# A change to a kernel

A Trainium2 kernel in Tile. Each change is traced through the code before it is run; then its result is given, and at the end why.

## The reference

~~~python
import numpy as np
import jax
import jax.numpy as jnp
def _softmax(x, axis=-1):
    return jax.nn.softmax(x, axis=axis)
def _gelu(x):
    return jax.nn.gelu(x, approximate=True)
def _silu(x):
    return jax.nn.silu(x)
def _sigmoid(x):
    return jax.nn.sigmoid(x)
def _layernorm(x, axis=-1, eps=1e-05):
    m = jnp.mean(x, axis=axis, keepdims=True)
    v = jnp.var(x, axis=axis, keepdims=True)
    return (x - m) / jnp.sqrt(v + eps)
def _scatter_add(tgt, idx, src, axis=0):
    return tgt.at[idx].add(src)
def _segment_sum(src, seg, n):
    return jax.ops.segment_sum(src, seg, n)
kernel_name = 'mk_prb_d1_jaxref_r4_9d34b8'
def setup_inputs(seed: int=0):
    np.random.seed(seed)
    _w = jnp.asarray
    def _L0_attn_setup():
        import jax, jax.numpy as jnp
        import numpy as np
        B, L, C, H, W = (4, 1024, 256, 16, 128)
        D = C // H
        STRIDE = W // 2
        def _local_attention(x, w_qkv, b_qkv, w_out, b_out):
            b, l, c = x.shape
            pad = -l % W
            x = jnp.pad(x, ((0, 0), (0, pad), (0, 0)))
            lp = l + pad
            qkv = (x @ w_qkv + b_qkv).reshape(b, lp, 3, H, D).transpose(2, 0, 3, 1, 4)
            q, k, v = (qkv[0], qkv[1], qkv[2])
            nw = (lp - W) // STRIDE + 1
            idx = jnp.arange(nw)[:, None] * STRIDE + jnp.arange(W)[None, :]
            qw = q[:, :, idx, :]
            kw = k[:, :, idx, :]
            vw = v[:, :, idx, :]
            scores = jnp.einsum('bhnqd,bhnkd->bhnqk', qw, kw) / jnp.sqrt(jnp.float32(D))
            probs = jax.nn.softmax(scores, axis=-1)
            ow = jnp.einsum('bhnqk,bhnkd->bhnqd', probs, vw)
            o = ow.transpose(0, 2, 3, 1, 4).reshape(b, nw * W, c)
            o = o @ w_out + b_out
            return o[:, :l, :]
        key = jax.random.key(seed)
        k0, k1, k2 = jax.random.split(key, 3)
        s = 0.02
        return {'x': jax.random.normal(k0, (B, L, C), jnp.float32), 'w_qkv': jax.random.normal(k1, (C, 3 * C), jnp.float32) * s, 'b_qkv': jnp.zeros((3 * C,), jnp.float32), 'w_out': jax.random.normal(k2, (C, C), jnp.float32) * s, 'b_out': jnp.zeros((C,), jnp.float32)}
    _L0_attn_in = _L0_attn_setup()
    def _L0_ffn_setup():
        import jax, jax.numpy as jnp
        import numpy as np
        TOP_K = 2
        key = jax.random.key(seed)
        k1, k2, k3, k4 = jax.random.split(key, 4)
        B, T, D, H, E = (2, 512, 256, 512, 8)
        x = jax.random.normal(k1, (B, T, D), dtype=jnp.float32)
        w12 = jax.random.normal(k2, (E, 2 * H, D), dtype=jnp.float32) * D ** (-0.5)
        w3 = jax.random.normal(k3, (E, D, H), dtype=jnp.float32) * H ** (-0.5)
        gate_w = jax.random.normal(k4, (E, D), dtype=jnp.float32) * D ** (-0.5)
        return {'x': x, 'w12': w12, 'w3': w3, 'gate_w': gate_w}
    _L0_ffn_in = _L0_ffn_setup()
    _d = {'L0_attn_x': _L0_attn_in['x'], 'L0_attn_w_qkv': _L0_attn_in['w_qkv'], 'L0_attn_b_qkv': _L0_attn_in['b_qkv'], 'L0_attn_w_out': _L0_attn_in['w_out'], 'L0_attn_b_out': _L0_attn_in['b_out'], 'L0_ffn_w12': _L0_ffn_in['w12'], 'L0_ffn_w3': _L0_ffn_in['w3'], 'L0_ffn_gate_w': _L0_ffn_in['gate_w']}
    _x0 = _d['L0_attn_x']
    _d['L0_attn_x'] = jax.random.normal(jax.random.fold_in(jax.random.key(seed), 1), (8, 512, 256), dtype=_x0.dtype)
    del _x0
    return _d
def reference(L0_attn_x, L0_attn_w_qkv, L0_attn_b_qkv, L0_attn_w_out, L0_attn_b_out, L0_ffn_w12, L0_ffn_w3, L0_ffn_gate_w):
    def _L0_attn_ref(x, w_qkv, b_qkv, w_out, b_out):
        import jax, jax.numpy as jnp
        import numpy as np
        B, L, C, H, W = (4, 1024, 256, 16, 128)
        D = C // H
        STRIDE = W // 2
        def _local_attention(x, w_qkv, b_qkv, w_out, b_out):
            b, l, c = x.shape
            pad = -l % W
            x = jnp.pad(x, ((0, 0), (0, pad), (0, 0)))
            lp = l + pad
            qkv = (x @ w_qkv + b_qkv).reshape(b, lp, 3, H, D).transpose(2, 0, 3, 1, 4)
            q, k, v = (qkv[0], qkv[1], qkv[2])
            nw = (lp - W) // STRIDE + 1
            idx = jnp.arange(nw)[:, None] * STRIDE + jnp.arange(W)[None, :]
            qw = q[:, :, idx, :]
            kw = k[:, :, idx, :]
            vw = v[:, :, idx, :]
            scores = jnp.einsum('bhnqd,bhnkd->bhnqk', qw, kw) / jnp.sqrt(jnp.float32(D))
            probs = jax.nn.softmax(scores, axis=-1)
            ow = jnp.einsum('bhnqk,bhnkd->bhnqd', probs, vw)
            o = ow.transpose(0, 2, 3, 1, 4).reshape(b, nw * W, c)
            o = o @ w_out + b_out
            return o[:, :l, :]
        return _local_attention(x, w_qkv, b_qkv, w_out, b_out)
    def _L0_ffn_ref(x, w12, w3, gate_w):
        import jax, jax.numpy as jnp
        import numpy as np
        TOP_K = 2
        E = gate_w.shape[0]
        H = w3.shape[-1]
        scores = jnp.einsum('btd,ed->bte', x, gate_w)
        topk_scores, topk_idx = jax.lax.top_k(scores, TOP_K)
        topk_probs = jax.nn.softmax(topk_scores, axis=-1)
        total_probs = jnp.sum(jax.nn.one_hot(topk_idx, E, dtype=topk_probs.dtype) * topk_probs[..., None], axis=-2)
        h12 = jnp.einsum('btd,ehd->bteh', x, w12)
        h1, h2 = (h12[..., :H], h12[..., H:])
        hidden = jax.nn.silu(h1) * h2
        expert_out = jnp.einsum('bteh,edh->bted', hidden, w3)
        y = jnp.sum(total_probs[..., None] * expert_out, axis=-2)
        return y
    x = L0_attn_x
    xn = _layernorm(x, axis=-1)
    x = x + _L0_attn_ref(xn, L0_attn_w_qkv, L0_attn_b_qkv, L0_attn_w_out, L0_attn_b_out) + _L0_ffn_ref(xn, L0_ffn_w12, L0_ffn_w3, L0_ffn_gate_w)
    return x
_drawn_inputs = setup_inputs
def setup_inputs(seed=0):
    import zlib
    import numpy as np
    out = dict(_drawn_inputs(seed))
    spreads = {'L0_attn_b_qkv': (0.0, 0.285), 'L0_attn_b_out': (0.0, 0.1)}
    factors = {'L0_attn_w_qkv': 7.014}
    for name, (base, spread) in spreads.items():
        noise = np.random.default_rng([zlib.crc32(name.encode()), seed]).standard_normal(out[name].shape)
        drawn = base * np.exp(spread * noise) if base else spread * noise
        out[name] = jnp.asarray(drawn.astype(out[name].dtype))
    for name, factor in factors.items():
        out[name] = (out[name] * factor).astype(out[name].dtype)
    return out
~~~

## The kernel

This version passes the check below.

~~~python
from contextlib import ExitStack
import concourse.bass as bass
import concourse.tile as tile
from concourse import mybir
from concourse.masks import make_identity
from concourse._compat import with_exitstack
F32 = mybir.dt.float32
I32 = mybir.dt.int32
AF = mybir.ActivationFunctionType
ALU = mybir.AluOpType
AX = mybir.AxisListType
PSUM = bass.MemoryType.PSUM
DRAM = bass.MemoryType.DRAM
PE = mybir.EngineType.PE
SP = mybir.EngineType.SP
P = 128
B, L, C = 8, 512, 256
HEADS, D = 16, 16
W, STRIDE = 128, 64
NWIN = L // W
LQ = (NWIN - 1) * STRIDE + W
E, FF = 8, 512
KC = C // P
FC = FF // P
NT = L // P
HP = 32
NJ = P // HP
NG = HEADS // NJ
VW = 18
NPAIR = HEADS // 2
VBUFS = 2
EPS = 1e-5
MASKED = -1e38
TT = B * NT
SLOTS = 2 * TT + E - 1
W3AT = KC * 2 * FF
EW = W3AT + FC * C
ROW = C + 4
GROUPS = ((0, 2), (2, 5), (5, 8))
TG = 3 * NT
SCAN = 8
REGION = B * L + P
SPARE = E * REGION
BEYOND = 1e6
FIRST = -(-(2 * GROUPS[0][1] * L - E * (P - 1)) // P)
EARLY = 24
BESIDE = 30
LATE = 20
TILE_US = 5.5
AHEAD = 12
SENDS = 6
@with_exitstack
def tile_attn_moe_block(
    ctx: ExitStack,
    tc: tile.TileContext,
    x: bass.AP,
    w_qk: bass.AP,
    b_qk: bass.AP,
    w_v: bass.AP,
    b_v: bass.AP,
    w_out: bass.AP,
    b_out: bass.AP,
    w12t: bass.AP,
    w3t: bass.AP,
    gate_wt: bass.AP,
    out: bass.AP,
):
    nc = tc.nc
    const = ctx.enter_context(tc.tile_pool(name="const", bufs=1))
    res = ctx.enter_context(tc.tile_pool(name="res", bufs=1))
    small = ctx.enter_context(tc.tile_pool(name="small", bufs=2))
    k5 = ctx.enter_context(tc.tile_pool(name="k5", bufs=5))
    we = ctx.enter_context(tc.tile_pool(name="we", bufs=3))
    k2 = ctx.enter_context(tc.tile_pool(name="k2", bufs=12))
    k1 = ctx.enter_context(tc.tile_pool(name="k1", bufs=12))
    ps_s = ctx.enter_context(tc.tile_pool(name="ps_s", bufs=4, space=PSUM))
    ps_h = ctx.enter_context(tc.tile_pool(name="ps_h", bufs=2, space=PSUM))
    ps_m = ctx.enter_context(tc.tile_pool(name="ps_m", bufs=1, space=PSUM))
    ps_t = ctx.enter_context(tc.tile_pool(name="ps_t", bufs=1, space=PSUM))
    dram = ctx.enter_context(tc.tile_pool(name="dram", bufs=1, space=DRAM))
    xg = dram.tile([SPARE + P, ROW], F32, name="xg")
    acc = dram.tile([(TT + 1) * P, C], F32, name="acc")
    row_all = res.tile([P, TT, ROW], F32, name="row_all")
    xnT = [res.tile([P, KC, L], F32, tag=f"xnT{b}", name=f"xnT{b}") for b in range(B)]
    def load(b, t0, t1):
        nc.sync.dma_start(
            out=row_all[:, b * NT + t0 : b * NT + t1, :C],
            in_=x[b, t0 * P : t1 * P].rearrange("(t p) c -> p t c", p=P),
        )
    for b in range(2):
        for t in range(0, NT, 2):
            load(b, t, t + 2)
    wqk = const.tile([P, KC, 2, NG, P], F32, name="wqk")
    nc.sync.dma_start(out=wqk, in_=w_qk.rearrange("(k p) s g m -> p k s g m", p=P))
    for b in range(2, B):
        load(b, 0, NT)
    wv_in = k5.tile([P, KC, HEADS, VW], F32, tag="k5", name="wv_in")
    nc.sync.dma_start(
        out=wv_in.rearrange("p k h d -> p k (h d)"),
        in_=w_v.rearrange("(k p) m -> p k m", p=P),
    )
    gw = const.tile([P, KC, P], F32, name="gw")
    nc.gpsimd.memset(gw, 0.0)
    nc.scalar.dma_start(
        out=gw[:, :, :E], in_=gate_wt.rearrange("(k p) e -> p k e", p=P)
    )
    bqk = const.tile([P, 2 * NG], F32, name="bqk")
    nc.scalar.dma_start(out=bqk, in_=b_qk)
    bv_in = k5.tile([P, HEADS * VW], F32, tag="k5", name="bv_in")
    nc.sync.dma_start(out=bv_in, in_=b_v.partition_broadcast(P))
    wo = const.tile([P, KC, C], F32, name="wo")
    for c in range(NG):
        nc.sync.dma_start(
            out=wo[c * HP : (c + 1) * HP],
            in_=w_out.rearrange("(c k r) m -> c r k m", c=NG, k=KC)[c],
        )
    bo = const.tile([P, C], F32, name="bo")
    nc.sync.dma_start(out=bo, in_=b_out.partition_broadcast(P))
    nc.sync.dma_start(
        out=acc[: TT * P].rearrange("(p r) c -> p (r c)", p=P),
        in_=x.rearrange("b (q r) c -> (b q) (r c)", q=P // B),
    )
    ident = const.tile([P, P], F32, name="ident")
    make_identity(nc, ident)
    none = const.tile([P, ROW], F32, name="none")
    nc.gpsimd.memset(none, 0.0)
    nc.gpsimd.iota(
        none[:, C : C + 1].bitcast(I32), pattern=[[0, 1]], base=TT * P, channel_multiplier=1
    )
    nc.sync.dma_start(out=xg[SPARE:], in_=none)
    nc.sync.dma_start(out=acc[TT * P :], in_=none[:, :C])
    nc.gpsimd.iota(
        row_all[:, :, C : C + 1].bitcast(I32),
        pattern=[[P, TT], [0, 1]],
        base=0,
        channel_multiplier=1,
    )
    order = const.tile([P, E], F32, name="order")
    for e in range(E):
        nc.gpsimd.memset(order[:, e : e + 1], float(e - E))
    region = const.tile([P, E], F32, name="region")
    for e in range(E):
        nc.gpsimd.memset(region[:, e : e + 1], float(e * REGION))
    afteri = const.tile([P, E], I32, name="afteri")
    nc.gpsimd.iota(afteri, pattern=[[REGION, E]], base=0, channel_multiplier=1)
    after = const.tile([P, E], F32, name="after")
    nc.gpsimd.tensor_copy(after, afteri)
    ones = const.tile([P, P], F32, name="ones")
    nc.gpsimd.memset(ones, 1.0)
    earlier = const.tile([P, P], F32, name="earlier")
    nc.gpsimd.affine_select(
        out=earlier,
        in_=ones,
        compare_op=ALU.is_gt,
        fill=0.0,
        base=0,
        pattern=[[1, P]],
        channel_multiplier=-1,
    )
    counti = const.tile([P, SLOTS], I32, name="counti")
    nc.gpsimd.iota(counti, pattern=[[1, SLOTS]], base=0, channel_multiplier=0)
    count = const.tile([P, SLOTS], F32, name="count")
    nc.gpsimd.tensor_copy(count, counti)
    scan = []
    for i in range(2):
        t = const.tile([P, SCAN + 1 + TG, E], F32, tag=f"scan{i}", name=f"scan{i}")
        nc.gpsimd.memset(t[:, : SCAN + 1, :], 0.0)
        scan.append(t)
    tiles = []
    shift = const.tile([P, E], F32, name="shift")
    nc.gpsimd.memset(shift, BEYOND)
    for i in range(2):
        t = const.tile([P, E + E], F32, tag=f"tiles{i}", name=f"tiles{i}")
        nc.gpsimd.memset(t[:, :E], 0.0)
        tiles.append(t)
    mpads = []
    for i in range(2):
        mpad = const.tile([P, NG, P], F32, tag=f"mpad{i}", name=f"mpad{i}")
        nc.gpsimd.memset(mpad, 0.0)
        mpads.append(mpad)
    vs = []
    for i in range(VBUFS):
        v = const.tile([P, NPAIR, 2 * HP], F32, tag=f"v{i}", name=f"v{i}")
        nc.gpsimd.memset(v, 0.0)
        vs.append(v)
    half = const.tile([P, 2 * HP], F32, name="half")
    nc.gpsimd.memset(half, 0.0)
    nc.gpsimd.memset(half[:, :D], 1.0)
    nc.gpsimd.memset(half[:, HP + D :], 1.0)
    wv = const.tile([P, KC, HEADS, D], F32, name="wv")
    nc.gpsimd.tensor_copy(wv, wv_in[:, :, :, :D])
    bv = small.tile([P, KC, NG, 2 * D], F32, tag="bv", name="bv", bufs=1)
    bv_heads = bv_in.rearrange("p (c k s d) -> p k c s d", c=NG, k=KC, s=2)
    for k in range(KC):
        nc.gpsimd.tensor_copy(
            bv[:, k].rearrange("p c (s d) -> p c s d", s=2), bv_heads[:, k, :, :, :D]
        )
    sides = ps_t.tile([P, 2, C], F32, tag="t", name="sides")
    def pass_bias():
        pb = ps_h.tile([P, 512], F32, tag="h", name="pb")
        for k in range(KC):
            nc.tensor.transpose(
                pb[:, k * P : (k + 1) * P], bv[:, k].rearrange("p c d -> p (c d)"), ident
            )
        bvs = small.tile([P, KC * P], F32, tag="bvs", name="bvs", bufs=1)
        nc.vector.tensor_copy(bvs, pb[:, : KC * P])
        pb = ps_h.tile([P, 512], F32, tag="h", name="pb")
        for k in range(KC):
            nc.tensor.matmul(
                pb[:, :C],
                bvs[:, k * P : (k + 1) * P],
                wo[:, k, :],
                start=(k == 0),
                stop=(k == KC - 1),
            )
        nc.vector.tensor_tensor(bo, pb[:, :C], bo, ALU.add)
    eps = const.tile([P, 1], F32, name="eps")
    nc.gpsimd.memset(eps, EPS)
    norms = []
    def measure(b):
        xn = row_all[:, b * NT : (b + 1) * NT, :C]
        mv = small.tile([P, NT, 2], F32, tag="mv", name="mv")
        for t in range(NT):
            st = small.tile([P, 6], F32, tag="st", name="st")
            nc.vector.bn_stats(st, xn[:, t, :])
            nc.vector.bn_aggr(mv[:, t, :], st)
        rstd = const.tile([P, NT], F32, tag=f"rstd{b}", name=f"rstd{b}")
        nc.scalar.activation(rstd, mv[:, :, 1], AF.Sqrt, bias=eps)
        nc.vector.reciprocal(rstd, rstd)
        off = const.tile([P, NT], F32, tag=f"off{b}", name=f"off{b}")
        nc.vector.scalar_tensor_tensor(
            off, mv[:, :, 0], -1.0, rstd, ALU.mult, ALU.mult
        )
        norms.append((rstd, off))
    def turn_tokens(b):
        xn = row_all[:, b * NT : (b + 1) * NT, :C]
        rstd, off = norms[b]
        for t in range(NT):
            if t % 2 or b < B // 2:
                nc.scalar.activation(
                    xn[:, t, :],
                    xn[:, t, :],
                    AF.Identity,
                    bias=off[:, t : t + 1],
                    scale=rstd[:, t : t + 1],
                )
            else:
                nc.vector.tensor_scalar(
                    xn[:, t, :],
                    xn[:, t, :],
                    rstd[:, t : t + 1],
                    off[:, t : t + 1],
                    ALU.mult,
                    ALU.add,
                )
        for k in range(KC):
            pt = ps_s.tile([P, L], F32, tag="s", name="pt")
            for t in range(NT):
                nc.tensor.transpose(
                    pt[:, t * P : (t + 1) * P], xn[:, t, k * P : (k + 1) * P], ident
                )
            if k % 2:
                nc.vector.tensor_copy(xnT[b][:, k, :], pt)
            else:
                nc.scalar.copy(xnT[b][:, k, :], pt)
    def gate(b):
        scores = ps_s.tile([P, NT, P], F32, tag="s", name="scores")
        for t in range(NT):
            for k in range(KC):
                nc.tensor.matmul(
                    scores[:, t, :],
                    xnT[b][:, k, t * P : (t + 1) * P],
                    gw[:, k, :],
                    start=(k == 0),
                    stop=(k == KC - 1),
                )
        return scores[:, :, :E]
    def desk(t, name):
        return small.tile([P, TG + 1, E], F32, tag=name, name=name)[:, :t, :]
    def row(t, name, dtype=F32):
        return small.tile([P, TG], dtype, tag=name, name=name)[:, :t]
    def over_e(t):
        return t.unsqueeze(2).to_broadcast([P, t.shape[-1], E])
    def part(n, name):
        return (
            const.tile([P, n], I32, name=f"expert_{name}"),
            const.tile([P, n], I32, name=f"begin_{name}"),
            const.tile([P, n], F32, name=f"less_{name}"),
        )
    early, later = part(FIRST, "early"), part(SLOTS - FIRST, "later")
    def entry(i):
        return (early, i) if i < FIRST else (later, i - FIRST)
    def choose(group, scores):
        t0, t = group[0] * NT, (group[1] - group[0]) * NT
        order_b = order.unsqueeze(1).to_broadcast([P, t, E])
        s, hit, one1, rest, one2, both = (
            desk(t, n) for n in ("s", "hit", "one1", "rest", "one2", "both")
        )
        m1, m2, first = row(t, "m1"), row(t, "m2"), row(t, "first")
        rows = row_all[:, t0 : t0 + t, :]
        def first_best(sc, m, one, first):
            nc.vector.tensor_reduce(m, sc, AX.X, ALU.max)
            nc.vector.tensor_tensor(hit, sc, over_e(m), ALU.is_ge)
            nc.vector.tensor_tensor(hit, hit, order_b, ALU.mult)
            nc.vector.tensor_reduce(first, hit, AX.X, ALU.min)
            nc.vector.tensor_tensor(one, order_b, over_e(first), ALU.is_equal)
        for i, part in enumerate(scores):
            nc.vector.tensor_copy(s[:, i * NT : (i + 1) * NT, :], part)
        first_best(s, m1, one1, rows[:, :, C + 1])
        nc.vector.scalar_tensor_tensor(rest, one1, MASKED, s, ALU.mult, ALU.add)
        first_best(rest, m2, one2, first)
        nc.vector.tensor_tensor(both, one1, one2, ALU.add)
        nc.vector.tensor_copy(scan[0][:, SCAN + 1 : SCAN + 1 + t, :], both)
        step, a = 1, 0
        while step <= t:
            nc.vector.tensor_tensor(
                scan[1 - a][:, SCAN : SCAN + 1 + t, :],
                scan[a][:, SCAN : SCAN + 1 + t, :],
                scan[a][:, SCAN - step : SCAN + 1 + t - step, :],
                ALU.add,
            )
            step, a = 2 * step, 1 - a
        before = desk(t + 1, "before")
        nc.vector.tensor_copy(before, scan[a][:, SCAN : SCAN + 1 + t, :])
        nc.vector.tensor_copy(scan[0][:, SCAN, :], before[:, t, :])
        nc.vector.tensor_tensor(m1, m1, m2, ALU.subtract)
        nc.scalar.activation(rows[:, :, C + 2], m1, AF.Tanh, scale=0.5)
        nc.vector.tensor_scalar(
            rows[:, :, C + 3], rows[:, :, C + 2], -0.5, 0.5, ALU.mult, ALU.add
        )
        return t0, t, one1, one2, both, before
    def place(t0, t, one1, one2, both, before):
        pr = bank("rank")[:, : t * E]
        nc.tensor.matmul(
            pr,
            ones,
            before[:, :t, :].rearrange("p t e -> p (t e)"),
            start=True,
            stop=False,
        )
        nc.tensor.matmul(
            pr, earlier, both.rearrange("p t e -> p (t e)"), start=False, stop=True
        )
        slot = desk(t, "slot")
        nc.vector.tensor_tensor(
            slot,
            pr.rearrange("p (t e) -> p t e", e=E),
            region.unsqueeze(1).to_broadcast([P, t, E]),
            ALU.add,
        )
        found = []
        for i, one in enumerate((one1, one2)):
            at, ix = row(t, "at"), row(t, f"ix{i}", I32)
            nc.vector.tensor_tensor(one, one, slot, ALU.mult)
            nc.vector.tensor_reduce(at, one, AX.X, ALU.add)
            nc.vector.tensor_copy(ix, at)
            found.append(ix)
        return t0, t, found
    def running(held):
        nc.vector.tensor_copy(tiles[0][:, E:], held)
        step, i = 1, 0
        while step < E:
            nc.vector.tensor_tensor(
                tiles[1 - i][:, E:],
                tiles[i][:, E:],
                tiles[i][:, E - step : 2 * E - step],
                ALU.add,
            )
            step, i = 2 * step, 1 - i
        return tiles[i][:, E:]
    def table(n, part, held, taken):
        expert, begin, less = part
        nc.vector.tensor_scalar(
            shift[:, : E - 1], held[:, : E - 1], float(-P), float(REGION), ALU.mult, ALU.add
        )
        if taken is not None:
            skip = small.tile([P, E], F32, tag="skip", name="skip", bufs=1)
            nc.vector.tensor_tensor(
                skip[:, : E - 1], taken[:, 1:], taken[:, : E - 1], ALU.subtract
            )
            nc.vector.scalar_tensor_tensor(
                shift[:, : E - 1],
                skip[:, : E - 1],
                float(P),
                shift[:, : E - 1],
                ALU.mult,
                ALU.add,
            )
        upto = running(held)
        past = small.tile([P, SLOTS, E], F32, tag="past", name="past", bufs=1)[:, :n, :]
        nc.vector.tensor_tensor(
            past,
            count[:, :n].unsqueeze(2).to_broadcast([P, n, E]),
            upto.unsqueeze(1).to_broadcast([P, n, E]),
            ALU.is_ge,
        )
        nc.vector.tensor_reduce(less, past[:, :, : E - 1], AX.X, ALU.add)
        nc.vector.tensor_copy(expert, less)
        nc.vector.tensor_scalar(less, less, float(-E), None, ALU.add)
        nc.vector.tensor_tensor(
            past, past, shift.unsqueeze(1).to_broadcast([P, n, E]), ALU.mult
        )
        to = small.tile([P, SLOTS], F32, tag="to", name="to", bufs=1)[:, :n]
        nc.vector.tensor_reduce(to, past, AX.X, ALU.add)
        nc.vector.scalar_tensor_tensor(to, count[:, :n], float(P), to, ALU.mult, ALU.add)
        if taken is not None:
            begun = small.tile([P, 1], F32, tag="begun", name="begun", bufs=1)
            nc.vector.tensor_scalar(begun, taken[:, :1], float(P), None, ALU.mult)
            nc.vector.tensor_scalar(to, to, begun, None, ALU.add)
        nc.vector.tensor_scalar(begin, to, float(SPARE), None, ALU.min)
    used = const.tile([P, 1 + E], F32, name="used")
    nc.gpsimd.memset(used, 0.0)
    whole = const.tile([P, E], F32, name="whole")
    def totals(before, t):
        total = bank("total")[:, :E]
        nc.tensor.matmul(total, ones, before[:, t, :], start=True, stop=True)
        return total
    def fill(total, most, off):
        full = small.tile([P, E, TT], F32, tag="full", name="full", bufs=1)[:, :, :most]
        rows = small.tile([P, E], F32, tag="rows", name="rows", bufs=1)
        nc.vector.tensor_scalar(rows, total, off, None, ALU.add)
        nc.vector.scalar_tensor_tensor(
            full,
            count[:, :most].unsqueeze(1).to_broadcast([P, E, most]),
            float(P),
            rows.unsqueeze(2).to_broadcast([P, E, most]),
            ALU.mult,
            ALU.is_lt,
        )
        held = small.tile([P, E], F32, tag="held", name="held", bufs=1)
        nc.vector.tensor_reduce(held, full, AX.X, ALU.add)
        return held
    def first_tiles(before, t):
        held = fill(totals(before, t), t, float(1 - P))
        table(FIRST, early, held, None)
        nc.vector.tensor_scalar(used[:, 1:], running(held), float(FIRST), None, ALU.min)
        nc.vector.tensor_tensor(whole, used[:, 1:], used[:, :E], ALU.subtract)
    def other_tiles(before, t):
        total = totals(before, t)
        beyond = small.tile([P, E], F32, tag="beyond", name="beyond", bufs=1)
        beyond_i = small.tile([P, E], I32, tag="beyond_i", name="beyond_i", bufs=1)
        nc.vector.tensor_tensor(beyond, total, after, ALU.add)
        nc.vector.tensor_copy(beyond_i, beyond)
        held = fill(total, TT, 0.0)
        nc.vector.tensor_tensor(held, held, whole, ALU.subtract)
        table(SLOTS - FIRST, later, held, whole)
        return beyond_i
    sent = []
    def send(rows, ix):
        i = nc.gpsimd.indirect_dma_start(
            out=xg,
            out_offset=bass.IndirectOffsetOnAxis(ap=ix, axis=0),
            in_=rows,
            in_offset=None,
        )
        if sent:
            tc.declare_no_dep(i.ins, group="sent", reason="no two rows go to one place")
        tc.add_to_no_dep_group("sent", i.ins)
        sent.append(i)
    def rows_of(t0, t, found):
        return [
            (row_all[:, t0 + i, :], ix[:, i : i + 1]) for i in range(t) for ix in found
        ]
    banks = [(ps_m, "m"), (ps_h, "h"), (ps_h, "h")]
    def bank(name):
        banks.append(banks.pop(0))
        pool, tag = banks[-1]
        return pool.tile([P, 512], F32, tag=tag, name=name)
    def attention(b):
        qT = k5.tile([P, NG, LQ], F32, tag="k5", name=f"qT{b}")
        kT = k5.tile([P, NG, LQ], F32, tag="k5", name=f"kT{b}")
        for g in range(NG):
            for side, dst in ((0, qT), (1, kT)):
                pq = bank("pq")
                for k in range(KC):
                    nc.tensor.matmul(
                        pq[:, :LQ],
                        wqk[:, k, side, g, :],
                        xnT[b][:, k, :LQ],
                        start=(k == 0),
                        stop=(k == KC - 1),
                    )
                bias = bqk[:, side * NG + g : side * NG + g + 1]
                if side == 0:
                    nc.vector.tensor_scalar(
                        dst[:, g, :], pq[:, :LQ], bias, D**-0.5, ALU.add, ALU.mult
                    )
                else:
                    nc.scalar.activation(
                        dst[:, g, :], pq[:, :LQ], AF.Identity, bias=bias
                    )
                yield
        for n in range(NWIN):
            yield from window(b, n, qT, kT)
    def window(b, n, qT, kT):
        w0 = n * STRIDE
        pv = bank("pval")
        for k in range(KC):
            nc.tensor.matmul(
                pv[:, :C],
                xnT[b][:, k, w0 : w0 + W],
                wv[:, k].rearrange("p h d -> p (h d)"),
                start=(k == 0),
                stop=(k == KC - 1),
            )
        v = vs[b % VBUFS]
        nc.scalar.copy(
            v.rearrange("p a (u d) -> p a u d", d=D)[:, :, ::3, :],
            pv[:, :C].rearrange("p (a u d) -> p a u d", a=NPAIR, d=D),
        )
        mpad = mpads[b % 2]
        scs = [ps_s.tile([P, NG, W], F32, tag="s", name=f"sc{j}") for j in range(NJ)]
        for g in range(NG):
            for j in range(NJ):
                rows = slice(j * HP, (j + 1) * HP)
                nc.tensor.matmul(
                    scs[j][:, g, :],
                    qT[rows, g, w0 : w0 + W],
                    kT[rows, g, w0 : w0 + W],
                    start=True,
                    stop=True,
                )
        for j in range(NJ):
            nc.vector.tensor_reduce(
                mpad[:, :, j * HP + D], scs[j], AX.X, ALU.max, negate=True
            )
        yield
        pm = bank("pm")
        for g in range(NG):
            nc.tensor.transpose(pm[:, g * P : (g + 1) * P], mpad[:, g, :], ident)
        qa = k2.tile([P, NG, W], F32, tag="k2", name="qa")
        nc.vector.tensor_tensor(
            qa, pm.rearrange("p (g q) -> p g q", g=NG), qT[:, :, w0 : w0 + W], ALU.add
        )
        yield
        sts = [ps_s.tile([P, NG, W], F32, tag="s", name=f"scT{j}") for j in range(NJ)]
        for g in range(NG):
            for j in range(NJ):
                rows = slice(j * HP, (j + 1) * HP)
                nc.tensor.matmul(
                    sts[j][:, g, :],
                    kT[rows, g, w0 : w0 + W],
                    qa[rows, g, :],
                    start=True,
                    stop=True,
                )
        prs = []
        for j in range(NJ):
            pr = k2.tile([P, NG, W], F32, tag="k2", name="pr")
            nc.scalar.activation(pr, sts[j], AF.Exp)
            prs.append(pr)
        yield
        po = ps_s.tile([P, 2, KC, W], F32, tag="s", name="po")
        for j in range(NJ):
            k, side = divmod(j, 2)
            half_ = slice(side * HP, (side + 1) * HP)
            for i, of in enumerate((lambda g: v[:, g * KC + k, half_], lambda g: half[:, half_])):
                for g in range(NG):
                    nc.tensor.matmul(
                        po[g * HP : (g + 1) * HP, i, k, :],
                        of(g),
                        prs[j][:, g, :],
                        start=(j == 0 and i == 0),
                        stop=(j == NJ - 1 and i == 1),
                        skip_group_check=True,
                    )
        oT = k1.tile([P, KC, W], F32, tag="k1", name="oT")
        nc.vector.reciprocal(oT, po[:, 1])
        nc.vector.tensor_tensor(oT, po[:, 0], oT, ALU.mult)
        yield
        pp = bank("pp")
        for k in range(KC):
            nc.tensor.matmul(
                pp[:, :C], oT[:, k, :], wo[:, k, :], start=(k == 0), stop=(k == KC - 1)
            )
        nc.vector.tensor_tensor(row_all[:, b * NT + n, :C], pp[:, :C], bo, ALU.add)
        yield
    def in_turn(gens):
        live, gens = [], list(gens)
        while gens or live:
            while gens and len(live) < 2:
                live.append(gens.pop(0))
            for g in list(live):
                if next(g, live) is live:
                    live.remove(g)
                else:
                    yield
    def fetch(i):
        g = k1.tile([P, ROW], F32, tag="k1", name="xgt")
        (_, begin, _), k = entry(i)
        at = nc.values_load(
            begin[0:1, k : k + 1],
            engines=(SP,),
            min_val=0,
            max_val=SPARE,
            skip_runtime_bounds_check_because="SPARE at most",
        )
        dma = nc.sync.dma_start(out=g, in_=xg[bass.ds(at, P), :])
        for s in sent[: n_early if i < FIRST else None]:
            tc.add_manual_dep(
                dma.ins,
                s.ins.name,
                mybir.DependencyInfo(
                    mybir.DependencyClass.Sync, mybir.DependencyReason.DATA
                ),
                reason="rows of any tile may come with any of these",
            )
        return g
    def turn(g):
        for k in range(KC):
            nc.tensor.transpose(
                sides[:, 0, k * P : (k + 1) * P], g[:, k * P : (k + 1) * P], ident
            )
        gT = k1.tile([P, KC, P], F32, tag="k1", name="xgT")
        nc.scalar.copy(gT.rearrange("p k t -> p (k t)"), sides[:, 0])
        return gT
    def weights(i):
        (expert, _, _), k = entry(i)
        e = nc.values_load(
            expert[0:1, k : k + 1],
            engines=(SP,),
            min_val=0,
            max_val=E - 1,
            skip_runtime_bounds_check_because="a count of at most E - 1",
        )
        w = we.tile([P, EW], F32, tag="we", name="we")
        nc.sync.dma_start(
            out=w[:, :W3AT].rearrange("p (k h) -> p k h", k=KC),
            in_=w12t[bass.ds(e, 1)].rearrange("o (k p) h -> p (o k) h", p=P),
        )
        nc.sync.dma_start(
            out=w[:, W3AT:].rearrange("p (k c) -> p k c", k=FC),
            in_=w3t[bass.ds(e, 1)].rearrange("o (k p) c -> p (o k) c", p=P),
        )
        return w
    def hidden(gT, w, half):
        p = ps_h.tile([P, FC, P], F32, tag="h", name=f"h{half + 1}")
        for f in range(FC):
            for k in range(KC):
                at = k * 2 * FF + half * FF + f * P
                nc.tensor.matmul(
                    p[:, f, :],
                    w[:, at : at + P],
                    gT[:, k, :],
                    start=(k == 0),
                    stop=(k == KC - 1),
                )
        return p.rearrange("p f t -> p (f t)")
    def gated(ph):
        s = k2.tile([P, FF], F32, tag="k2", name="tanh")
        nc.scalar.activation(s, ph[0], AF.Tanh, scale=0.5)
        nc.vector.scalar_tensor_tensor(s, s, 1.0, ph[0], ALU.add, ALU.mult)
        hid = k2.tile([P, FF], F32, tag="k2", name="hid")
        nc.vector.tensor_tensor(hid, ph[1], s, ALU.mult)
        return hid
    def project(i, g, hid, w):
        py = sides[:, 1]
        for f in range(FC):
            nc.tensor.matmul(
                py,
                hid[:, f * P : (f + 1) * P],
                w[:, W3AT + f * C : W3AT + (f + 1) * C],
                start=(f == 0),
                stop=(f == FC - 1),
            )
        (_, _, less), k = entry(i)
        wt = small.tile([P, 2], F32, tag="wt", name="wt")
        nc.vector.scalar_tensor_tensor(
            wt[:, 0:1],
            g[:, C + 1 : C + 2],
            less[:, k : k + 1],
            g[:, C + 2 : C + 3],
            ALU.is_equal,
            ALU.mult,
        )
        nc.vector.tensor_scalar(
            wt[:, 1:2], wt[:, 0:1], g[:, C + 3 : C + 4], 0.5, ALU.add, ALU.mult
        )
        y = k1.tile([P, C], F32, tag="k1", name="y")
        nc.vector.tensor_scalar(y, py, wt[:, 1:2], None, ALU.mult)
        nc.gpsimd.indirect_dma_start(
            out=acc,
            out_offset=bass.IndirectOffsetOnAxis(
                ap=g[:, C : C + 1].bitcast(I32), axis=0
            ),
            in_=y,
            in_offset=None,
            compute_op=ALU.add,
        )
    def experts():
        got = [fetch(0), fetch(1)]
        ws = [weights(0), weights(1)]
        turned = turn(got[0])
        before = None
        for i in range(SLOTS):
            if i + 2 == FIRST:
                send_all()
            if i + 2 < SLOTS:
                got.append(fetch(i + 2))
            ph = [hidden(turned, ws[i], 0)]
            yield 1.8
            if i + 1 < SLOTS:
                following = turn(got[i + 1])
            ph.append(hidden(turned, ws[i], 1))
            hid = gated(ph)
            yield 2.0
            if before is not None:
                project(*before)
            if i + 2 < SLOTS:
                ws.append(weights(i + 2))
            yield 1.7
            before = (i, got[i], hid, ws[i])
            turned = following
        project(*before)
    def finish(b, n0, n1):
        a = k5.tile([P, NT, C], F32, tag="k5", name="a")[:, : n1 - n0, :]
        at = b * L + n0 * P
        nc.sync.dma_start(
            out=a, in_=acc[at : at + (n1 - n0) * P, :].rearrange("(t p) c -> p t c", p=P)
        )
        def add():
            r = row_all[:, b * NT + n0 : b * NT + n1, :C]
            nc.vector.tensor_tensor(r, r, a, ALU.add)
            nc.sync.dma_start(
                out=out[b, n0 * P : n1 * P, :].rearrange("(t p) c -> p t c", p=P), in_=r
            )
        return add
    with tc.manual_schedule(engines={PE}):
        stages = in_turn(attention(b) for b in range(B))
        n_stages = B * (2 * NG + 5 * NWIN)
        done = 0
        def stage(n):
            nonlocal done
            for _ in range(n):
                next(stages)
                done += 1
        (b0, b1), (b2, b3), (b4, b5) = GROUPS
        for b in range(b1):
            measure(b)
        for b in range(b1):
            turn_tokens(b)
        chosen = choose(GROUPS[0], [gate(b) for b in range(b1)])
        for b in range(b1, B):
            measure(b)
        turn_tokens(b2)
        stage(2)
        rows = place(*chosen)
        for r in rows_of(*rows):
            send(*r)
        n_early = len(sent)
        first_tiles(chosen[-1], chosen[1])
        stage(2)
        scores = []
        for b in range(b2 + 1, b3 + 1):
            if b < b3:
                turn_tokens(b)
            scores.append(gate(b - 1))
            stage(1)
        chosen = choose(GROUPS[1], scores)
        pass_bias()
        stage(7)
        waiting = rows_of(*place(*chosen))
        while done < EARLY:
            stage(1)
            if waiting and len(sent) < n_early + AHEAD:
                send(*waiting.pop(0))
        del banks[1:]
        def third():
            nonlocal chosen
            scores = []
            for b in range(b4, b5 + 1):
                if b < b5:
                    turn_tokens(b)
                    yield
                if b > b4:
                    scores.append(gate(b - 1))
                    yield
            chosen = choose(GROUPS[2], scores)
            yield
            yield
            waiting.extend(rows_of(*place(*chosen)))
            yield
            beyond = other_tiles(chosen[-1], chosen[1])
            waiting.extend((none, beyond[:, e : e + 1]) for e in range(E))
            yield
        steps = third()
        all_sent = False
        def send_all():
            nonlocal all_sent
            for _ in steps:
                pass
            while waiting:
                send(*waiting.pop(0))
            all_sent = True
        due, at = 0.0, 0.0
        for us in experts():
            at += us
            if at < FIRST * TILE_US:
                due += us * BESIDE / (FIRST * TILE_US)
            else:
                due += us * (n_stages - LATE - EARLY - BESIDE) / (
                    (SLOTS - FIRST) * TILE_US
                )
            while due >= 1.0 and done < n_stages - LATE:
                stage(1)
                due -= 1.0
            if not all_sent:
                next(steps, None)
                next(steps, None)
                for _ in range(SENDS // 3):
                    if waiting:
                        send(*waiting.pop(0))
        while done < n_stages - LATE:
            stage(1)
        ready = []
        for b in range(B - 2):
            ready.append(finish(b, 0, NT))
            for _ in range(3):
                next(stages, None)
            if b:
                ready.pop(0)()
        for _ in stages:
            pass
        for b in range(B - 2, B):
            ready.append(finish(b, 0, NT))
            ready.pop(0)()
        for add in ready:
            add()
def kernel(
    L0_attn_x,
    L0_attn_w_qkv,
    L0_attn_b_qkv,
    L0_attn_w_out,
    L0_attn_b_out,
    L0_ffn_w12,
    L0_ffn_w3,
    L0_ffn_gate_w,
):
    import numpy as np
    import concourse.bacc as bacc
    from concourse.bass_utils import run_bass_kernel_spmd
    w_qkv = np.asarray(L0_attn_w_qkv).reshape(C, 3, HEADS, D)
    b_qkv = np.asarray(L0_attn_b_qkv).reshape(3, HEADS, D)
    f32 = np.float32
    w_qk = np.zeros((C, 2, HEADS, HP), f32)
    w_qk[..., :D] = w_qkv[:, :2]
    b_qk = np.zeros((2, HEADS, HP), f32)
    b_qk[..., :D] = b_qkv[:2]
    b_qk[1, :, D] = 1.0
    w_v = np.zeros((C, HEADS, VW), f32)
    w_v[..., :D] = w_qkv[:, 2]
    b_v = np.zeros((HEADS, VW), f32)
    b_v[..., :D] = b_qkv[2]
    b_v[:, D] = 1.0
    ins = {
        "x": np.asarray(L0_attn_x),
        "w_qk": w_qk.reshape(C, 2, NG, P),
        "b_qk": b_qk.reshape(2 * NG, P).T,
        "w_v": w_v.reshape(C, HEADS * VW),
        "b_v": b_v.reshape(HEADS * VW),
        "w_out": np.asarray(L0_attn_w_out),
        "b_out": np.asarray(L0_attn_b_out),
        "w12t": np.asarray(L0_ffn_w12).transpose(0, 2, 1),
        "w3t": np.asarray(L0_ffn_w3).transpose(0, 2, 1),
        "gate_wt": np.asarray(L0_ffn_gate_w).T,
    }
    nc = bacc.Bacc("TRN2", target_bir_lowering=False, num_devices=1)
    arrays, args = {}, []
    for name, a in ins.items():
        a = np.ascontiguousarray(a)
        arrays[f"in_{name}"] = a
        args.append(
            nc.dram_tensor(
                f"in_{name}", a.shape, mybir.dt.from_np(a.dtype), kind="ExternalInput"
            ).ap()
        )
    args.append(nc.dram_tensor("out_0", (B, L, C), F32, kind="ExternalOutput").ap())
    with tile.TileContext(nc) as tc:
        tile_attn_moe_block(tc, *args)
    r = run_bass_kernel_spmd(nc, [arrays], core_ids=[0])
    return r.results[0]["out_0"]
~~~

## The check

Each version is built for the chip and then run in the instruction-level simulator with its race detector on. The run must end, and the outputs must be finite and agree with the reference within bounds. A version can fail by a data race, a semaphore race, a deadlock, NaN or inf, wrong values, a read of memory that it has not written, or a refusal by the build. The simulator fills memory that was never written with NaN and refuses most reads of bytes that still belong to an earlier tile. Tile gives a tile its slot at its first write; tiles of one tag take their slots in the order in which the code first writes them, while other ready work may be reordered; a deadlock over slots is found when the kernel is built.

## Change 1, to the kernel above

~~~diff
--- before.py
+++ after.py
@@ -596,6 +596,11 @@
             skip_runtime_bounds_check_because="SPARE at most",
         )
         dma = nc.sync.dma_start(out=g, in_=xg[bass.ds(at, P), :])
+        if i < FIRST:
+            tc.declare_no_dep(
+                dma.ins, group="sent", reason="no row of these tiles is among those sent later"
+            )
+            tc.add_to_no_dep_group("sent", dma.ins)
         for s in sent[: n_early if i < FIRST else None]:
             tc.add_manual_dep(
                 dma.ins,
~~~

### Trace

1. Single hunk, in `fetch`. After `dma = nc.sync.dma_start(out=g, in_=xg[bass.ds(at, P), :])`, when `i < FIRST`, the read of `xg` is declared free of dependencies on group "sent" and then joins that group. It touches only ordering on the DRAM tile `xg`. No tile, tag, bank, shape or index changes, and no engine instruction is added.

2. Counts. GROUPS[0] is (0, 2), so the first group holds 8 token tiles and 1024 tokens with two experts each, 2048 rows. FIRST = ceil((2048 - 8*127)/128) = ceil(1032/128) = 9. So fetches 0 to 8 are changed. `rows_of` gives 8 * 2 = 16 sends, so `n_early` = 16. Before `experts()` starts, up to AHEAD = 12 more may be in `sent`.

3. Which edges vanish? First, fetch 0 to 8 against sends already issued. Second, sends issued later, which call `declare_no_dep(i.ins, group="sent")` against a group that now holds these fetches, so their write-after-read wait goes too. The edge to the `none` store at `xg[SPARE:]` is not in the group.

4. Is the read-after-write on early rows still ordered? The loop `for s in sent[: n_early if i < FIRST else None]` follows the hunk and adds Sync edges to sends 0 to 15. Whether the builder applies the group rule to manual edges is not printed; the printed order adds the manual edges last, as explicit Sync dependencies. On that reading every early scatter completes before fetch 0, 4 or 8 begins.

5. Can a first tile contain a row sent later? `first_tiles` calls `fill(totals(before, t), t, float(1 - P))`: tile k counts when 128k < total - 127, that is total >= 128(k+1). So held is floor(total/128), full tiles only. The sum of floors over 8 experts is at least (2048 - 8*127)/128, so at least 9. Entries 0 to 8 therefore all name full tiles.

6. Addresses by hand. In `table`, `to` = 128*count plus, for each passed expert, REGION - 128*held. With held = (2, 1, ...), entry 0 starts at 0, entry 1 at 128, entry 2 at 256 + 4224 - 256 = 4224, the start of expert 1's region. Entry 8, the last, still lies below the total held, so it starts at e*REGION + 128k with k < held.

7. Where do later sends land? `scan[0][:, SCAN, :]` receives `before[:, t, :]`, carrying earlier counts into the next group; `place` sums them through `ones`. Ranks in groups 1 and 2 start at the early total, which is at least 128*held. Their rows are past every first tile. The `beyond` padding starts at the final total, `after` adding e*REGION and the partition, past it as well. The suspicion of a write under a first read finds no shared byte.

8. Is every byte of the 128 rows written? Ranks 0 to total-1 are all early, and the 16 sends carry all ROW columns from `row_all`. No unwritten bytes are read.

9. Might the spare-block store lose its edge behind the sends? Early tiles do not read SPARE. Also the first send carries no group exemption, because `if sent:` is false, and the fetch waits on it.

10. Could a wait on sends 0 to 15 be met by increments of sends 16 to 27? The Trainium skill warns that two DMAs in flight sharing a semaphore can fill one another's count. Partial waits already arise here: `nc.vector.tensor_tensor(row_all[:, b * NT + n, :C], ...)` must wait for the sends that read that row tile, with later sends outstanding. How Tile separates these counts is not printed, but the kind of wait is not new.

11. Tiles from FIRST on: at i = 7, `if i + 2 == FIRST: send_all()` runs before fetch 9. Fetch 9 then takes edges to all of `sent`; the hunk skips it. Its order is intact.

12. Deadlock? Edges are only removed. WAR on `g` slots of tag "k1" concerns other memory.

13. Weighing. The riskiest access is fetch 0 to 8 running beside the sends of groups 1 and 2. Full-tile `fill(..., float(1 - P))` keeps their bytes disjoint, and the `n_early` manual edges cover the data read. What remains is how a race detector views dynamic rows beside a scatter; the mutually unordered sends already depend on its seeing actual rows or respecting the group. The forecast is a pass.

Verdict before the run: it passes the check (chance of passing: 77 in 100).

### Result

The version produced NaN or inf.

~~~text
NonfiniteError: xg_90 has 21840 nan elements, 65.625%
~~~

## Trying a fix

The message reports 21840 NaN elements in `xg_90`, 65.625%. One `fetch` covers 128 rows of `ROW` = 260, or 33280 elements; 21840 is 84 rows, leaving 44 written. Entries 0 to 8 are full tiles carried by sends 0 to 15, so a read with 84 unwritten rows likely ran after only a few of these. The hunk's `declare_no_dep(dma.ins, group="sent", ...)` names a group holding those sixteen producers; step 4's manual edges on the same pairs likely yield to the exemption. Fetches from `FIRST` on carry no exemption and keep their edges. A repair must exempt only the pairs of early fetches and later sends. Dropping the declaration alone would leave fetches and producers sharing "sent", so separate groups are safer.

~~~diff
--- before.py
+++ after.py
@@ -447,4 +447,5 @@
         return beyond_i
     sent = []
+    n_early = 0
     def send(rows, ix):
         i = nc.gpsimd.indirect_dma_start(
@@ -456,5 +457,9 @@
         if sent:
             tc.declare_no_dep(i.ins, group="sent", reason="no two rows go to one place")
-        tc.add_to_no_dep_group("sent", i.ins)
+        if n_early and len(sent) > n_early:
+            tc.declare_no_dep(
+                i.ins, group="late", reason="its rows are in no other send and no early tile"
+            )
+        tc.add_to_no_dep_group("late" if n_early else "sent", i.ins)
         sent.append(i)
     def rows_of(t0, t, found):
@@ -599,7 +604,7 @@
         if i < FIRST:
             tc.declare_no_dep(
-                dma.ins, group="sent", reason="no row of these tiles is among those sent later"
-            )
-            tc.add_to_no_dep_group("sent", dma.ins)
+                dma.ins, group="late", reason="no row of these tiles is among those sent later"
+            )
+            tc.add_to_no_dep_group("late", dma.ins)
         for s in sent[: n_early if i < FIRST else None]:
             tc.add_manual_dep(
~~~

Sends 0 to 15 stay in "sent", while later sends and early fetches share "late". No declaration then spans an early fetch and its producers, so the sixteen manual edges should hold. Ten later sends precede fetch 0, so "late" already exists. Two declarations on one send are new, and sends now run beside early reads: the race detector must accept disjoint dynamic rows and uncounted semaphore increments. That is the main remaining risk. Chance of passing: 70 in 100.

The patched version passed the check.

The pass bears out that the early fetches need their edges to sends 0 to 15, and the patch restores them by separate groups, so it cures the fault. It does not show by itself that a declaration overrides manual edges, since automatic edges to those sends may return as well. No part of the change is given up: early fetches and later sends stay mutually exempt. The patched version was not run on a chip.

## Why change 1 failed

An exemption by group covers each member of the group, and every send joined "sent", the producers included. Before the change the early fetches were outside that group, so their automatic read-after-write edges and the manual ones stood together. That a declaration overrides a manual edge is likely, not printed. A chip could read stale rows too: the Trainium skill's DMA page asks for a wait on the first DMA's completion semaphore.

The trace in hindsight. Step 4 went wrong. It noted that the effect of the group rule on manual edges is not printed, then took "the printed order adds the manual edges last" as enough for every early scatter to complete before the fetch. Position in the source was not evidence that an edge survives the exemption. Step 3 had already found the lost edges to sends already issued, and step 4 let them go.

The reason string, "no row of these tiles is among those sent later", covers only the later sends, while the group named also holds the earlier ones. The patched version makes the two agree.

Step 9 is right that early tiles do not read SPARE, but false about the first send. That send skips `declare_no_dep`, but it does join the group, and the fetch's own declaration against "sent" names that pair too.

The counts in steps 2 and 5 and the disjointness in step 7 hold. Step 8 shows that the 16 sends cover the rows, but its "No unwritten bytes are read" also needs the order, and the run refutes it. Step 13 repeats the error of step 4 where it says that the `n_early` manual edges cover the data read.

To carry over. When a read is declared independent of a group, list every member of that group and check that each either writes none of the bytes read or is ordered with the read by a path that the exemption leaves in place. Do not count on a manual edge to restore a pair that the declaration exempts.
